# A change to a kernel

A Trainium2 kernel in Tile for eight cores. Each change is traced through the code before it is run; then its result is given, and at the end why.

## The reference

~~~python
import numpy as np
import jax
import jax.numpy as jnp
def _softmax(x, axis=-1):
    return jax.nn.softmax(x, axis=axis)
def _gelu(x):
    return jax.nn.gelu(x, approximate=True)
def _silu(x):
    return jax.nn.silu(x)
def _sigmoid(x):
    return jax.nn.sigmoid(x)
def _layernorm(x, axis=-1, eps=1e-05):
    m = jnp.mean(x, axis=axis, keepdims=True)
    v = jnp.var(x, axis=axis, keepdims=True)
    return (x - m) / jnp.sqrt(v + eps)
def _scatter_add(tgt, idx, src, axis=0):
    return tgt.at[idx].add(src)
def _segment_sum(src, seg, n):
    return jax.ops.segment_sum(src, seg, n)
kernel_name = 'mk_prb_d1_jaxref_r4_09bffb'
def setup_float32(seed: int=0):
    np.random.seed(seed)
    _w = jnp.asarray
    def _L0_attn_setup():
        import jax, jax.numpy as jnp
        import numpy as np
        import math
        N_EMBD = 512
        N_HEADS = 16
        HEAD_DIM = N_EMBD // N_HEADS
        CTX = 512
        def alibi_bias(seq_len: int, n_heads: int) -> jnp.ndarray:
            i = jnp.arange(seq_len)[:, None]
            j = jnp.arange(seq_len)[None, :]
            pos = jnp.where(j <= i, (j - i).astype(jnp.float32), 0.0)
            slopes = 2.0 ** (-8.0 / jnp.arange(1, n_heads + 1, dtype=jnp.float32))
            return slopes[:, None, None] * pos[None, :, :]
        def causal_mask(seq_len: int) -> jnp.ndarray:
            i = jnp.arange(seq_len)[:, None]
            j = jnp.arange(seq_len)[None, :]
            return jnp.where(j > i, -jnp.inf, 0.0).astype(jnp.float32)
        key = jax.random.key(0)
        k_x, k_qkv, k_o = jax.random.split(key, 3)
        scale = 1.0 / math.sqrt(N_EMBD)
        x = jax.random.normal(k_x, (2, CTX, N_EMBD), dtype=jnp.float32)
        W_qkv = jax.random.normal(k_qkv, (N_EMBD, 3 * N_EMBD), dtype=jnp.float32) * scale
        W_o = jax.random.normal(k_o, (N_EMBD, N_EMBD), dtype=jnp.float32) * scale
        return {'x': x, 'W_qkv': W_qkv, 'W_o': W_o}
    _L0_attn_in = _L0_attn_setup()
    def _L0_ffn_setup():
        import jax, jax.numpy as jnp
        import numpy as np
        B, S, H, E = (4, 512, 512, 8)
        key = jax.random.key(0)
        k_x, k_wg, k_w, k_b = jax.random.split(key, 4)
        x = jax.random.normal(k_x, (B, S, H), dtype=jnp.float32)
        wg = jax.random.normal(k_wg, (H, E), dtype=jnp.float32) * (1.0 / np.sqrt(H))
        W = jax.random.normal(k_w, (E, H, H), dtype=jnp.float32) * (1.0 / np.sqrt(H))
        b = jax.random.normal(k_b, (E, H), dtype=jnp.float32) * 0.01
        return {'x': x, 'wg': wg, 'W': W, 'b': b}
    _L0_ffn_in = _L0_ffn_setup()
    _d = {'L0_attn_x': _L0_attn_in['x'], 'L0_attn_W_qkv': _L0_attn_in['W_qkv'], 'L0_attn_W_o': _L0_attn_in['W_o'], 'L0_ffn_wg': _L0_ffn_in['wg'], 'L0_ffn_W': _L0_ffn_in['W'], 'L0_ffn_b': _L0_ffn_in['b']}
    _x0 = _d['L0_attn_x']
    _d['L0_attn_x'] = jax.random.normal(jax.random.fold_in(jax.random.key(0), 1), (2, 2048, 512), dtype=_x0.dtype)
    del _x0
    return _d
def reference_float32(L0_attn_x, L0_attn_W_qkv, L0_attn_W_o, L0_ffn_wg, L0_ffn_W, L0_ffn_b):
    def _L0_attn_ref(x, W_qkv, W_o):
        import jax, jax.numpy as jnp
        import numpy as np
        import math
        N_EMBD = 512
        N_HEADS = 16
        HEAD_DIM = N_EMBD // N_HEADS
        CTX = 512
        def alibi_bias(seq_len: int, n_heads: int) -> jnp.ndarray:
            i = jnp.arange(seq_len)[:, None]
            j = jnp.arange(seq_len)[None, :]
            pos = jnp.where(j <= i, (j - i).astype(jnp.float32), 0.0)
            slopes = 2.0 ** (-8.0 / jnp.arange(1, n_heads + 1, dtype=jnp.float32))
            return slopes[:, None, None] * pos[None, :, :]
        def causal_mask(seq_len: int) -> jnp.ndarray:
            i = jnp.arange(seq_len)[:, None]
            j = jnp.arange(seq_len)[None, :]
            return jnp.where(j > i, -jnp.inf, 0.0).astype(jnp.float32)
        bsz, seq_len, n_embd = x.shape
        qkv = jnp.einsum('bsd,de->bse', x, W_qkv)
        q, k, v = jnp.split(qkv, 3, axis=-1)
        def to_heads(t):
            return t.reshape(bsz, seq_len, N_HEADS, HEAD_DIM).transpose(0, 2, 1, 3)
        q, k, v = (to_heads(q), to_heads(k), to_heads(v))
        attn = jnp.einsum('bhqd,bhkd->bhqk', q, k) / math.sqrt(HEAD_DIM)
        attn = attn + alibi_bias(seq_len, N_HEADS)[None] + causal_mask(seq_len)[None, None]
        attn = jax.nn.softmax(attn, axis=-1)
        y = jnp.einsum('bhqk,bhkd->bhqd', attn, v)
        y = y.transpose(0, 2, 1, 3).reshape(bsz, seq_len, n_embd)
        return jnp.einsum('bsd,de->bse', y, W_o)
    def _L0_ffn_ref(x, wg, W, b):
        import jax, jax.numpy as jnp
        import numpy as np
        B, S, H, E = (4, 512, 512, 8)
        Bv, Sv, Hv = x.shape
        Ev = W.shape[0]
        xt = x.reshape(-1, Hv)
        logits = xt @ wg
        probs = jax.nn.softmax(logits, axis=-1)
        idx = jnp.argmax(probs, axis=-1)
        gate = jnp.take_along_axis(probs, idx[:, None], axis=1)
        onehot = jax.nn.one_hot(idx, Ev, dtype=x.dtype)
        expert_out = jnp.einsum('nh,eoh->neo', xt, W) + b[None, :, :]
        combine = onehot * gate
        out = jnp.einsum('ne,neo->no', combine, expert_out)
        return out.reshape(Bv, Sv, Hv)
    x = L0_attn_x
    xn = _layernorm(x, axis=-1)
    x = x + _L0_attn_ref(xn, L0_attn_W_qkv, L0_attn_W_o) + _L0_ffn_ref(xn, L0_ffn_wg, L0_ffn_W, L0_ffn_b)
    return x
_drawn_inputs = setup_float32
def setup_float32(seed=0):
    import zlib
    import numpy as np
    out = dict(_drawn_inputs(seed))
    spreads = {}
    factors = {'L0_ffn_b': 8.0}
    for name, (base, spread) in spreads.items():
        noise = np.random.default_rng([zlib.crc32(name.encode()), seed]).standard_normal(out[name].shape)
        drawn = base * np.exp(spread * noise) if base else spread * noise
        out[name] = jnp.asarray(drawn.astype(out[name].dtype))
    for name, factor in factors.items():
        out[name] = (out[name] * factor).astype(out[name].dtype)
    return out
def setup_inputs():
    return {k: jnp.asarray(v).astype(jnp.bfloat16) for k, v in setup_float32(0).items()}
def reference(**inputs):
    out = reference_float32(**{k: v.astype(jnp.float32) for k, v in inputs.items()})
    return jax.tree.map(lambda v: v.astype(jnp.bfloat16), out)
~~~

## The kernel

This version passes the check below.

~~~python
import math
import ml_dtypes
import numpy as np
import concourse.bass as bass
import concourse.tile as tile
from concourse import mybir
dt = mybir.dt
BF, F32 = dt.bfloat16, dt.float32
AF = mybir.ActivationFunctionType
ALU = mybir.AluOpType
AX = mybir.AxisListType
G8 = [list(range(8))]
NR = 12
def input_shard_spec():
    return {"L0_ffn_W": (("core_a", "core_b", "hbm"), None, None)}
def _bf(a):
    return np.asarray(a, np.float32).astype(ml_dtypes.bfloat16)
def _pieces(v):
    out, r = [], np.float64(np.float32(v))
    for _ in range(3):
        p = np.float64(_bf(r).astype(np.float32))
        out.append(p)
        r = r - p
    return out
def _alibi_tables():
    t = np.zeros((4, 4, 2, NR, 2048), np.float32)
    pos = np.arange(2048)
    blk, loc = (pos // 128) * 128, pos % 128
    for hc in range(4):
        for half in range(2):
            for z in range(2):
                h = 4 * hc + half + 2 * z
                slope = np.float32(2.0) ** np.float32(-8.0 / (h + 1))
                s = _pieces(slope)
                q, k = t[hc, half, z], t[hc, 2 + half, z]
                for r in range(3):
                    k[r], q[r] = blk, s[r]
                    k[3 + r], q[3 + r] = loc, s[r]
                    k[6 + r], q[6 + r] = s[r], -blk
                    k[9 + r], q[9 + r] = s[r], -loc
    return _bf(t)
def kernel(tc: tile.TileContext, ins: dict, outs: list) -> None:
    nc = tc.nc
    x, wqkv, wo = ins["L0_attn_x"], ins["L0_attn_W_qkv"], ins["L0_attn_W_o"]
    wg, we, eb = ins["L0_ffn_wg"], ins["L0_ffn_W"], ins["L0_ffn_b"]
    out = outs[0]
    P = 128
    tabs = nc.inline_tensor(_alibi_tables(), name="alibi_tabs")
    mk = np.zeros((P, 4), np.float32)
    r = np.arange(P) // 32
    sc = 1.0 / math.sqrt(32.0)
    mk[:, 0] = (r % 2 == 0) * sc
    mk[:, 1] = (r % 2 == 1) * sc
    mk[:, 2] = r % 2 == 0
    mk[:, 3] = r % 2 == 1
    mkd = nc.inline_tensor(mk, name="rowmask")
    cz = np.zeros((P, 448), np.float32)
    rr = np.arange(64)
    for z in (0, 64):
        cz[z + rr, rr] = 1.0
        cz[z + rr, 128 + 64 + rr] = 1.0
        cz[z : z + 64, 256:320] = np.where(rr[None, :] < rr[:, None], -1e30, 0.0)
        cz[z : z + 64, 320:448] = np.where(np.arange(128)[None, :] < 64 + rr[:, None], -1e30, 0.0)
    czd = nc.inline_tensor(_bf(cz), name="causal")
    from contextlib import ExitStack
    with ExitStack() as st:
        cst = st.enter_context(tc.sbuf_pool(name="cst", bufs=1))
        xin = st.enter_context(tc.sbuf_pool(name="xin", bufs=2))
        wk = st.enter_context(tc.sbuf_pool(name="wk", bufs=4))
        sm = st.enter_context(tc.sbuf_pool(name="sm", bufs=4))
        pp = st.enter_context(tc.sbuf_pool(name="pp", bufs=6))
        ps_s = st.enter_context(tc.psum_pool(name="ps_s", bufs=2))
        ps_a = st.enter_context(tc.psum_pool(name="ps_a", bufs=1))
        ps_o = st.enter_context(tc.psum_pool(name="ps_o", bufs=2))
        pid = nc.sync.partition_id()
        pida = nc.scalar.partition_id()
        pidt = nc.tensor.partition_id()
        b4 = (pidt // 4) * 4
        xo = cst.tile([P, 4, 512], BF, name="xo")
        xv = x[bass.ds(pid // 4, 1), :, :].rearrange("b (g j p) d -> j p (b g) d", j=4, p=P)
        for g in range(4):
            nc.sync.dma_start(
                out=xo[:, g : g + 1, :], in_=xv[bass.ds(pid % 4, 1), :, g : g + 1, :].rearrange("a p g d -> (a p) g d")
            )
        ident = cst.tile([P, P], BF, name="ident")
        nc.gpsimd.memset(ident[:], 0.0)
        nc.gpsimd.affine_select(
            out=ident[:], in_=ident[:], compare_op=ALU.not_equal, fill=1.0,
            base=0, pattern=[[-1, P]], channel_multiplier=1,
        )
        wq = cst.tile([P, 4, 3, P], BF, name="wq")
        wv = wqkv[:, :].rearrange("(k p) (s c) -> p k s c", p=P, s=3)
        for s in range(3):
            nc.scalar.dma_start(out=wq[:, :, s, :], in_=wv[:, :, s, bass.ds((pida % 4) * P, P)])
        msk = cst.tile([P, 4], F32, name="msk")
        nc.scalar.dma_start(out=msk[:], in_=mkd[:, :])
        cau = cst.tile([P, 448], BF, name="cau")
        nc.scalar.dma_start(out=cau[:], in_=czd[:, :])
        tab = [cst.tile([P, 2048], BF, name=f"tab{i}") for i in range(4)]
        for i in range(4):
            (nc.vector if i % 2 else nc.gpsimd).memset(tab[i][:].bitcast(dt.uint32), 0)
            for z in range(2):
                base = 64 * z + (32 if i % 2 == 0 else 0)
                nc.scalar.dma_start(
                    out=tab[i][base : base + NR, :],
                    in_=tabs[bass.ds(pida % 4, 1), i, z, :, :].rearrange("a r n -> (a r) n"),
                )
        wet = cst.tile([P, 4, 512], BF, name="wet")
        nc.sync.dma_start(out=wet[:], in_=we[0, :, :].rearrange("(t p) h -> p t h", p=P))
        wgt = cst.tile([P, 4, 8], BF, name="wgt")
        nc.sync.dma_start(out=wgt[:], in_=wg[:, :].rearrange("(k p) e -> p k e", p=P))
        ebt = cst.tile([8, 512], BF, name="ebt")
        nc.sync.dma_start(out=ebt[:], in_=eb[:, :])
        wot = cst.tile([P, 4, 512], BF, name="wot")
        nc.sync.dma_start(out=wot[:], in_=wo[:, :].rearrange("(k p) o -> p k o", p=P))
        nhalf = cst.tile([P, 4], F32, name="nhalf")
        nc.gpsimd.memset(nhalf[:], -0.5)
        def transpose4(src, dst, cp):
            pt = ps_o.tile([P, 4, P], BF, name="pt", tag="o")
            for k in range(4):
                nc.tensor.transpose(out=pt[:, k, :], in_=src[:, k * P : (k + 1) * P], identity=ident[:])
            cp(dst, pt[:])
        vcopy = lambda o, i: nc.vector.tensor_copy(o, i)
        scopy = lambda o, i: nc.scalar.copy(o, i)
        QT = [[cst.tile([P, 512], BF, name=f"q{g}{h}") for h in range(2)] for g in range(4)]
        KT = [[cst.tile([P, 512], BF, name=f"k{g}{h}") for h in range(2)] for g in range(4)]
        VT = [cst.tile([P, 4, 4, 33], BF, name=f"v{g}") for g in range(4)]
        for g in range(4):
            nc.gpsimd.memset(VT[g][:, :, :, 32:33], 1.0)
        xno = cst.tile([P, 4, 512], BF, name="xno")
        xoT = [cst.tile([P, 4, P], BF, name=f"xoT{g}") for g in range(4)]
        XA = [cst.tile([P, 4, 8, P], BF, name=f"XA{g}") for g in range(4)]
        mv = cst.tile([P, 4, 2], F32, name="mv")
        rs = cst.tile([P, 4], F32, name="rs")
        def norm(i):
            bs = sm.tile([P, 6], F32, name="bs")
            nc.vector.bn_stats(out=bs[:], in_=xo[:, i, :])
            nc.vector.bn_aggr(out=mv[:, i, :], in_=bs[:])
            ve = sm.tile([P, 1], F32, name="ve")
            nc.vector.tensor_scalar_add(ve[:], mv[:, i, 1:2], 1e-5)
            nc.gpsimd.tensor_tensor(out=rs[:, i : i + 1], in0=ve[:], in1=nhalf[:, 0:1], op=ALU.pow)
            nm = sm.tile([P, 1], F32, name="nm")
            nc.vector.scalar_tensor_tensor(
                out=nm[:], in0=mv[:, i, 0:1], scalar=-1.0, in1=rs[:, i : i + 1], op0=ALU.mult, op1=ALU.mult
            )
            nc.vector.tensor_scalar(
                out=xno[:, i, :], in0=xo[:, i, :], scalar1=rs[:, i : i + 1], scalar2=nm[:], op0=ALU.mult, op1=ALU.add
            )
            transpose4(xno[:, i, :], xoT[i][:], scopy)
            with tc.collective(replica_groups=G8, shared_outs=[XA[i][:]], sems=1) as cc:
                (recv,) = cc.sems
                inc = cc.remote_dma_broadcast_einops(
                    XA[i][:], xoT[i][:], remote_sem=recv, repeat="R p k c -> S p k R c"
                )
                cc.wait_inc(recv, inc, acquire=[XA[i][:]])
        def prep(g):
            for s, dst in ((0, QT[g]), (1, KT[g])):
                ps = ps_o.tile([P, 512], F32, name="pqk", tag="o")
                for k in range(4):
                    nc.tensor.matmul(
                        ps[:], wq[:, k, s, :], XA[g][:, k, bass.ds(b4, 4), :], start=(k == 0), stop=(k == 3)
                    )
                    yield 512
                for h in range(2):
                    nc.vector.scalar_tensor_tensor(
                        out=dst[h][:], in0=ps[:], scalar=msk[:, 2 * s + h : 2 * s + h + 1],
                        in1=tab[2 * s + h][:, g * 512 : (g + 1) * 512], op0=ALU.mult, op1=ALU.add,
                    )
            ps = ps_o.tile([P, 4, 4, 32], F32, name="pv", tag="o")
            for i in range(4):
                for k in range(4):
                    nc.tensor.matmul(
                        ps[:, i, :, :], XA[g][:, k, bass.ds(b4 + i, 1), :].rearrange("p a c -> p (a c)"), wq[:, k, 2, :],
                        start=(k == 0), stop=(k == 3),
                    )
                yield 512
            (scopy if g == 0 else vcopy)(VT[g][:, :, :, 0:32], ps[:])
        zer = cst.tile([P, 264], BF, name="zer")
        nc.gpsimd.memset(zer[:], 0.0)
        yT = [cst.tile([P, 2, 512], BF, name=f"yT{g}") for g in range(4)]
        class Attn:
            def __init__(self, t):
                self.t, self.g, self.c0 = t, t // 2, (t % 2) * 256
                self.units = [(t, 0), (t, 1)] + [(m, h) for m in range(t) for h in range(2)]
                self.P = {}
                self.acc = None
            def qk(self, n):
                m, half = self.units[n]
                diag = m == self.t
                g, c0 = self.g, self.c0
                S = ps_s.tile([P, 2, 512], F32, name="S")
                for j in range(2):
                    kb = 2 * m + j
                    q0 = 128 if diag and j else 0
                    for hh in range(2):
                        z = slice(64 * hh, 64 * hh + 64)
                        nc.tensor.matmul(
                            S[:, hh, j * 256 : j * 256 + 256 - q0],
                            KT[kb // 4][half][z, (kb % 4) * P : (kb % 4 + 1) * P],
                            QT[g][half][z, c0 + q0 : c0 + 256],
                            start=True, stop=not diag, skip_group_check=diag,
                        )
                    if diag:
                        for lo, n_, c in ((0, 64, 256), (128, 128, 320)):
                            for hh in range(2):
                                z = slice(64 * hh, 64 * hh + 64)
                                nc.tensor.matmul(
                                    S[:, hh, j * 256 : j * 256 + n_], cau[z, lo : lo + 128], cau[z, c : c + n_],
                                    start=False, stop=(lo > 0), skip_group_check=True,
                                )
                w = 384 if diag else 512
                Pt = pp.tile([P, 2, 512], BF, name="Pt")
                nc.scalar.activation(Pt[:, :, 0:w], S[:, :, 0:w], AF.Exp)
                self.P[n] = Pt
            def pv(self, n):
                m, half = self.units[n]
                diag = m == self.t
                if self.acc is None:
                    self.acc = [ps_a.tile([P, 2, 4, 33], F32, name=f"acc{z}") for z in range(2)]
                    for z in range(2):
                        zs = slice(64 * z, 64 * z + 64)
                        nc.tensor.matmul(
                            self.acc[z][:], zer[zs, 0:P], zer[zs, :], start=True, stop=False, skip_group_check=True
                        )
                Pt = self.P.pop(n)
                for j in range(2):
                    kb = 2 * m + j
                    for hh in range(2):
                        head = half + 2 * hh
                        for qb in range(1 if diag and j else 0, 2):
                            c = 256 + (qb - 1) * P if diag and j else j * 256 + qb * P
                            for z in range(2):
                                zs = slice(64 * z, 64 * z + 64)
                                nc.tensor.matmul(
                                    self.acc[z][:, qb, head, :], Pt[zs, hh, c : c + P], VT[kb // 4][zs, kb % 4, head, :],
                                    start=False, stop=(n == len(self.units) - 1), skip_group_check=True,
                                )
            def norm(self):
                acc = self.acc
                o1 = wk.tile([P, 2, 4, 33], F32, name="o1", bufs=2)
                nc.vector.tensor_copy(o1[:], acc[1][:])
                o0 = wk.tile([P, 2, 4, 33], F32, name="o0", bufs=2)
                nc.vector.tensor_tensor(out=o0[:], in0=acc[0][:], in1=o1[:], op=ALU.add)
                rec = sm.tile([P, 2, 4, 1], F32, name="rec")
                nc.vector.reciprocal(rec[:], o0[:, :, :, 32:33])
                self.y = wk.tile([P, 2, 4, 32], BF, name="y")
                nc.vector.tensor_tensor(
                    out=self.y[:], in0=o0[:, :, :, 0:32], in1=rec[:].to_broadcast([P, 2, 4, 32]), op=ALU.mult
                )
            def trans(self):
                pt = ps_o.tile([P, 2, P], BF, name="pty", tag="o")
                for qb in range(2):
                    nc.tensor.transpose(
                        out=pt[:, qb, :], in_=self.y[:, qb, :, :].rearrange("p h d -> p (h d)"), identity=ident[:]
                    )
                for d in range(2):
                    nc.vector.tensor_copy(
                        yT[self.g][:, d, self.c0 : self.c0 + 256], pt[:].rearrange("p a b -> p (a b)")
                    )
        Wall = cst.tile([P, 8, 2048], BF, name="Wall")
        wT = cst.tile([P, 4, 512], BF, name="wT")
        acc_m = cst.tile([P, 4, 512], F32, name="acc_m")
        comb = cst.tile([P, 4, 8], F32, name="comb")
        combT = cst.tile([8, 512], BF, name="combT")
        def share_w():
            for tt in range(4):
                transpose4(wet[:, tt, :], wT[:, :, tt * P : (tt + 1) * P], vcopy)
                yield 512
            with tc.collective(replica_groups=G8, shared_outs=[Wall[:]], sems=1) as cc:
                (recv,) = cc.sems
                inc = cc.remote_dma_broadcast_einops(
                    Wall[:], wT[:].rearrange("p k o -> p (k o)"), remote_sem=recv, repeat="R p f -> S p R f"
                )
                cc.wait_inc(recv, inc, acquire=[Wall[:]])
        iota8 = cst.tile([P, 8], F32, name="iota8")
        nc.gpsimd.iota(iota8[:], pattern=[[1, 8]], base=0, channel_multiplier=0, allow_small_or_imprecise_dtypes=True)
        ones = cst.tile([P, P], BF, name="ones")
        nc.gpsimd.memset(ones[:], 1.0)
        def route():
            sg = ps_o.tile([P, 8], F32, name="sg", tag="o")
            for k in range(4):
                nc.tensor.matmul(sg[:], ones[:], wgt[:, k, :], start=(k == 0), stop=(k == 3))
            sgs = sm.tile([P, 8], F32, name="sgs", bufs=1)
            nc.vector.tensor_copy(sgs[:], sg[:])
            nmean = sm.tile([P, 4], F32, name="nmean", bufs=1)
            nc.vector.tensor_scalar_mul(nmean[:], mv[:, :, 0], -1.0)
            lg = sm.tile([P, 4, 8], F32, name="lg", bufs=1)
            mx = sm.tile([P, 4, 8], F32, name="mx", bufs=1)
            ix = sm.tile([P, 4, 8], dt.uint32, name="ix", bufs=1)
            ixf = sm.tile([P, 4], F32, name="ixf", bufs=1)
            ssum = sm.tile([P, 4], F32, name="ssum", bufs=1)
            for i in range(4):
                xr = wk.tile([P, 4, P], BF, name="xr")
                transpose4(xo[:, i, :], xr[:], vcopy)
                yield 512
                pl = ps_o.tile([P, 8], F32, name="pl", tag="o")
                for k in range(4):
                    nc.tensor.matmul(pl[:], xr[:, k, :], wgt[:, k, :], start=(k == 0), stop=(k == 3))
                nc.vector.scalar_tensor_tensor(
                    out=lg[:, i, :], in0=sgs[:], scalar=nmean[:, i : i + 1], in1=pl[:], op0=ALU.mult, op1=ALU.add
                )
                nc.vector.tensor_scalar_mul(lg[:, i, :], lg[:, i, :], rs[:, i : i + 1])
                nc.vector.max(out=mx[:, i, :], in_=lg[:, i, :])
                nc.vector.max_index(out=ix[:, i, :], in_max=mx[:, i, :], in_values=lg[:, i, :])
            nmx = sm.tile([P, 4, 1], F32, name="nmx", bufs=1)
            nc.vector.tensor_copy(ixf[:], ix[:, :, 0])
            nc.vector.tensor_copy(nmx[:], mx[:, :, 0:1])
            nc.vector.tensor_tensor(out=lg[:], in0=lg[:], in1=nmx[:].to_broadcast([P, 4, 8]), op=ALU.subtract)
            el = sm.tile([P, 4, 8], F32, name="el", bufs=1)
            nc.scalar.activation(el[:], lg[:], AF.Exp)
            nc.vector.reduce_sum(out=ssum[:], in_=el[:], axis=AX.X)
            gate = sm.tile([P, 4], F32, name="gate", bufs=1)
            nc.vector.reciprocal(gate[:], ssum[:])
            cb = sm.tile([P, 8], BF, name="cb")
            for i in range(4):
                nc.vector.tensor_scalar(
                    out=comb[:, i, :], in0=iota8[:], scalar1=ixf[:, i : i + 1], scalar2=gate[:, i : i + 1],
                    op0=ALU.is_equal, op1=ALU.mult,
                )
                cb = sm.tile([P, 8], BF, name="cb")
                nc.vector.tensor_copy(cb[:], comb[:, i, :])
                pt = ps_o.tile([8, P], BF, name="ptc", tag="o")
                nc.tensor.transpose(out=pt[:], in_=cb[:], identity=ident[:])
                nc.vector.tensor_copy(combT[:, i * P : (i + 1) * P], pt[:])
                yield 128
        def moe(i):
            for e in range(8):
                ps = ps_o.tile([P, 512], F32, name="pm", tag="o")
                for k in range(4):
                    nc.tensor.matmul(
                        ps[:], xoT[i][:, k, :], Wall[:, e, k * 512 : (k + 1) * 512],
                        start=(k == 0), stop=(k == 3),
                    )
                    yield 512
                nc.vector.scalar_tensor_tensor(
                    out=acc_m[:, i, :], in0=ps[:], scalar=comb[:, i, e : e + 1],
                    in1=(xo[:, i, :] if e == 0 else acc_m[:, i, :]), op0=ALU.mult, op1=ALU.add,
                )
        ov = out[:, :, :].rearrange("b (g j p) d -> g p b j d", j=4, p=P)
        yrs = [None] * 4
        def exchange(g):
            yr = yrs[g] = wk.tile([P, 8, P], BF, name=f"yr{g}", bufs=1)
            with tc.collective(replica_groups=G8, shared_outs=[yr[:]], sems=1) as cc:
                (recv,) = cc.sems
                inc = cc.remote_dma_broadcast_einops(
                    yr[:], yT[g][:].rearrange("p b (j f) -> p (b j) f", j=4), remote_sem=recv, rearrange="R p S f -> S p R f"
                )
                cc.wait_inc(recv, inc, acquire=[yr[:]])
        def finish(g):
            yr = yrs[g]
            ps = ps_o.tile([P, 512], F32, name="pwo", tag="o")
            nc.tensor.matmul(ps[:], combT[:, g * P : (g + 1) * P], ebt[:], start=True, stop=False)
            for q in range(4):
                nc.tensor.matmul(
                    ps[:], yr[:, bass.ds(b4 + q, 1), :].rearrange("p a c -> p (a c)"), wot[:, q, :],
                    start=False, stop=(q == 3),
                )
                yield 512
            og = wk.tile([P, 512], BF, name=f"og{g}", bufs=1)
            nc.vector.tensor_tensor(out=og[:], in0=ps[:], in1=acc_m[:, g, :], op=ALU.add)
            oa = wk.tile([P, 8, 512], BF, name="oa", bufs=2)
            with tc.collective(replica_groups=G8, shared_outs=[oa[:]], sems=1) as cc:
                (recv,) = cc.sems
                inc = cc.remote_dma_broadcast_einops(oa[:], og[:], remote_sem=recv, repeat="R p f -> S p R f")
                cc.wait_inc(recv, inc, acquire=[oa[:]])
            for b in range(2):
                nc.sync.dma_start(out=ov[g, :, b, :, :], in_=oa[:, 4 * b : 4 * b + 4, :])
        def mark(name):
            done.add(name)
            yield 0
        done = set()
        for i in range(4):
            norm(i)
        for _ in prep(0):
            pass
        def chain():
            yield from prep(1)
            done.add("prep1")
            yield from share_w()
            yield from prep(2)
            done.add("prep2")
            yield from route()
            yield from prep(3)
            done.add("prep3")
            yield from moe(0)
            yield from moe(1)
            yield from finish(0)
            yield from moe(2)
            yield from finish(1)
            yield from moe(3)
        work = chain()
        rate = [2100, 2100, 1500, 1500, 2600, 2600, 2600, 2600]
        debt = 0
        def fill(cols, until=None):
            nonlocal debt
            debt += cols
            while debt > 0 or (until and until not in done):
                c = next(work, None)
                if c is None:
                    debt = 0
                    break
                debt -= c
        ats = [Attn(t) for t in range(8)]
        seq = [(a, n) for a in ats for n in range(len(a.units))]
        with tc.manual_schedule(engines={mybir.EngineType.PE}):
            pend = None
            for i in range(0, len(seq) + 2, 2):
                for d in range(2):
                    if i + d < len(seq):
                        a, n = seq[i + d]
                        a.qk(n)
                    if i + d >= 2:
                        a, n = seq[i + d - 2]
                        a.pv(n)
                if i >= 2:
                    a, n = seq[i - 1]
                    if n == len(a.units) - 1:
                        a.norm()
                        pend = a
                nxt = seq[i + 2] if i + 2 < len(seq) else None
                if i < len(seq):
                    fill(rate[seq[i][0].t], until=f"prep{nxt[0].g}" if nxt and nxt[1] == 0 and nxt[0].t % 2 == 0 else None)
                if pend is not None:
                    pend.trans()
                    if pend.t % 2:
                        exchange(pend.g)
                    pend = None
            for _ in work:
                pass
            for g in (2, 3):
                for _ in finish(g):
                    pass
~~~

## The check

Each version is built for the chip and then run in the instruction-level simulator with its race detector on. The run must end, and the outputs must be finite and agree with the reference within bounds. A version can fail by a data race, a semaphore race, a deadlock, NaN or inf, wrong values, a read of memory that it has not written, or a refusal by the build. The simulator fills memory that was never written with NaN and refuses most reads of bytes that still belong to an earlier tile. Tile gives a tile its slot at its first write; tiles of one tag take their slots in the order in which the code first writes them, while other ready work may be reordered; a deadlock over slots is found when the kernel is built.

## Change 1, to the kernel above

~~~diff
--- before.py
+++ after.py
@@ -54,14 +54,8 @@
     mk[:, 2] = r % 2 == 0
     mk[:, 3] = r % 2 == 1
     mkd = nc.inline_tensor(mk, name="rowmask")
-    cz = np.zeros((P, 448), np.float32)
-    rr = np.arange(64)
-    for z in (0, 64):
-        cz[z + rr, rr] = 1.0
-        cz[z + rr, 128 + 64 + rr] = 1.0
-        cz[z : z + 64, 256:320] = np.where(rr[None, :] < rr[:, None], -1e30, 0.0)
-        cz[z : z + 64, 320:448] = np.where(np.arange(128)[None, :] < 64 + rr[:, None], -1e30, 0.0)
-    czd = nc.inline_tensor(_bf(cz), name="causal")
+    tri = np.where(np.arange(P)[None, :] < np.arange(P)[:, None], 0.0, 3.0e38)
+    czd = nc.inline_tensor(_bf(tri), name="causal")
     from contextlib import ExitStack
     with ExitStack() as st:
         cst = st.enter_context(tc.sbuf_pool(name="cst", bufs=1))
@@ -76,26 +70,34 @@
         pida = nc.scalar.partition_id()
         pidt = nc.tensor.partition_id()
         b4 = (pidt // 4) * 4
+        xl = cst.tile([P, 4, 512], BF, name="xl")
+        xlv = x[bass.ds(pid // 4, 1), 0:512, :].rearrange("b (i p) d -> p (b i) d", p=P)
         xo = cst.tile([P, 4, 512], BF, name="xo")
-        xv = x[bass.ds(pid // 4, 1), :, :].rearrange("b (g j p) d -> j p (b g) d", j=4, p=P)
-        for g in range(4):
-            nc.sync.dma_start(
-                out=xo[:, g : g + 1, :], in_=xv[bass.ds(pid % 4, 1), :, g : g + 1, :].rearrange("a p g d -> (a p) g d")
-            )
+        xv = x[bass.ds(pid // 4, 1), :, :].rearrange("b (g z j c) d -> j (b z) c g d", z=2, j=4, c=64)
+        wq = cst.tile([P, 4, 3, P], BF, name="wq")
+        wv = wqkv[:, :].rearrange("(k p) (s c) -> p k s c", p=P, s=3)
+        def load_own(g):
+            for z in range(2):
+                nc.sync.dma_start(
+                    out=xo[64 * z : 64 * z + 64, g, :],
+                    in_=xv[bass.ds(pid % 4, 1), z, :, g, :].rearrange("a c d -> (a c) d"),
+                )
+        nc.sync.dma_start(out=xl[:, 0, :], in_=xlv[:, 0, :])
+        nc.sync.dma_start(out=xl[:, 1, :], in_=xlv[:, 1, :])
+        for s in range(3):
+            nc.scalar.dma_start(out=wq[:, :, s, :], in_=wv[:, :, s, bass.ds((pida % 4) * P, P)])
+        load_own(1)
+        nc.sync.dma_start(out=xl[:, 2:4, :], in_=xlv[:, 2:4, :])
+        for g in (2, 3, 0):
+            load_own(g)
         ident = cst.tile([P, P], BF, name="ident")
         nc.gpsimd.memset(ident[:], 0.0)
         nc.gpsimd.affine_select(
             out=ident[:], in_=ident[:], compare_op=ALU.not_equal, fill=1.0,
             base=0, pattern=[[-1, P]], channel_multiplier=1,
         )
-        wq = cst.tile([P, 4, 3, P], BF, name="wq")
-        wv = wqkv[:, :].rearrange("(k p) (s c) -> p k s c", p=P, s=3)
-        for s in range(3):
-            nc.scalar.dma_start(out=wq[:, :, s, :], in_=wv[:, :, s, bass.ds((pida % 4) * P, P)])
         msk = cst.tile([P, 4], F32, name="msk")
         nc.scalar.dma_start(out=msk[:], in_=mkd[:, :])
-        cau = cst.tile([P, 448], BF, name="cau")
-        nc.scalar.dma_start(out=cau[:], in_=czd[:, :])
         tab = [cst.tile([P, 2048], BF, name=f"tab{i}") for i in range(4)]
         for i in range(4):
             (nc.vector if i % 2 else nc.gpsimd).memset(tab[i][:].bitcast(dt.uint32), 0)
@@ -105,14 +107,20 @@
                     out=tab[i][base : base + NR, :],
                     in_=tabs[bass.ds(pida % 4, 1), i, z, :, :].rearrange("a r n -> (a r) n"),
                 )
+        cau = cst.tile([P, P], BF, name="cau")
+        nc.scalar.dma_start(out=cau[:], in_=czd[:, :])
         wet = cst.tile([P, 4, 512], BF, name="wet")
         nc.sync.dma_start(out=wet[:], in_=we[0, :, :].rearrange("(t p) h -> p t h", p=P))
         wgt = cst.tile([P, 4, 8], BF, name="wgt")
         nc.sync.dma_start(out=wgt[:], in_=wg[:, :].rearrange("(k p) e -> p k e", p=P))
-        ebt = cst.tile([8, 512], BF, name="ebt")
-        nc.sync.dma_start(out=ebt[:], in_=eb[:, :])
+        ebt = cst.tile([P, 512], BF, name="ebt")
+        nc.gpsimd.memset(ebt[:], 0.0)
+        nc.sync.dma_start(out=ebt[0:8, :], in_=eb[:, :])
         wot = cst.tile([P, 4, 512], BF, name="wot")
         nc.sync.dma_start(out=wot[:], in_=wo[:, :].rearrange("(k p) o -> p k o", p=P))
+        warm = sm.tile([P, 1], F32, name="warm", bufs=1)
+        nc.gpsimd.memset(warm[:], 0.0)
+        nc.scalar.activation(warm[:], warm[:], AF.Exp)
         nhalf = cst.tile([P, 4], F32, name="nhalf")
         nc.gpsimd.memset(nhalf[:], -0.5)
         def transpose4(src, dst, cp):
@@ -129,59 +137,73 @@
             nc.gpsimd.memset(VT[g][:, :, :, 32:33], 1.0)
         xno = cst.tile([P, 4, 512], BF, name="xno")
         xoT = [cst.tile([P, 4, P], BF, name=f"xoT{g}") for g in range(4)]
-        XA = [cst.tile([P, 4, 8, P], BF, name=f"XA{g}") for g in range(4)]
+        XL = [cst.tile([P, 4, 256], BF, name=f"XL{z}") for z in range(2)]
+        XA = [None] + [cst.tile([P, 8, 8, 64], BF, name=f"XA{g}") for g in range(1, 4)]
         mv = cst.tile([P, 4, 2], F32, name="mv")
         rs = cst.tile([P, 4], F32, name="rs")
-        def norm(i):
+        mvl = cst.tile([P, 4, 2], F32, name="mvl")
+        rsl = cst.tile([P, 4], F32, name="rsl")
+        def stats(src, mv, rs, i):
             bs = sm.tile([P, 6], F32, name="bs")
-            nc.vector.bn_stats(out=bs[:], in_=xo[:, i, :])
+            nc.vector.bn_stats(out=bs[:], in_=src[:, i, :])
             nc.vector.bn_aggr(out=mv[:, i, :], in_=bs[:])
             ve = sm.tile([P, 1], F32, name="ve")
             nc.vector.tensor_scalar_add(ve[:], mv[:, i, 1:2], 1e-5)
             nc.gpsimd.tensor_tensor(out=rs[:, i : i + 1], in0=ve[:], in1=nhalf[:, 0:1], op=ALU.pow)
+        def apply(src, mv, rs, i, dst):
             nm = sm.tile([P, 1], F32, name="nm")
             nc.vector.scalar_tensor_tensor(
                 out=nm[:], in0=mv[:, i, 0:1], scalar=-1.0, in1=rs[:, i : i + 1], op0=ALU.mult, op1=ALU.mult
             )
             nc.vector.tensor_scalar(
-                out=xno[:, i, :], in0=xo[:, i, :], scalar1=rs[:, i : i + 1], scalar2=nm[:], op0=ALU.mult, op1=ALU.add
+                out=dst, in0=src[:, i, :], scalar1=rs[:, i : i + 1], scalar2=nm[:], op0=ALU.mult, op1=ALU.add
             )
-            transpose4(xno[:, i, :], xoT[i][:], scopy)
+        def share_x(i):
             with tc.collective(replica_groups=G8, shared_outs=[XA[i][:]], sems=1) as cc:
                 (recv,) = cc.sems
                 inc = cc.remote_dma_broadcast_einops(
-                    XA[i][:], xoT[i][:], remote_sem=recv, repeat="R p k c -> S p k R c"
+                    XA[i][:], xoT[i][:].rearrange("p k (z c) -> p (k z) c", z=2), remote_sem=recv,
+                    repeat="R p k c -> S p k R c",
                 )
                 cc.wait_inc(recv, inc, acquire=[XA[i][:]])
-        def prep(g):
+        def qk_in(g, k, z):
+            if g == 0:
+                return XL[z][:, k, :]
+            if z is None:
+                return XA[g][:, 2 * k : 2 * k + 2, bass.ds(b4, 4), :].rearrange("p z r c -> p z (r c)")
+        def v_in(g, k, i):
+            z, h = i // 2, i % 2
+            if g == 0:
+                return XL[z][:, k, h * P : (h + 1) * P]
+            return XA[g][:, 2 * k + z, bass.ds(b4 + 2 * h, 2), :].rearrange("p r c -> p (r c)")
+        def prep(g, z=None):
+            lo, n = (0, 512) if z is None else (256 * z, 256)
             for s, dst in ((0, QT[g]), (1, KT[g])):
-                ps = ps_o.tile([P, 512], F32, name="pqk", tag="o")
+                ps = ps_o.tile([P, n], F32, name="pqk", tag="o")
+                for k in range(4):
+                    nc.tensor.matmul(ps[:], wq[:, k, s, :], qk_in(g, k, z), start=(k == 0), stop=(k == 3))
+                    yield n
+                for h in range(2):
+                    nc.vector.scalar_tensor_tensor(
+                        out=dst[h][:, lo : lo + n], in0=ps[:], scalar=msk[:, 2 * s + h : 2 * s + h + 1],
+                        in1=tab[2 * s + h][:, g * 512 + lo : g * 512 + lo + n], op0=ALU.mult, op1=ALU.add,
+                    )
+            ps = ps_o.tile([P, n // P, 4, 32], F32, name="pv", tag="o")
+            for i in range(n // P):
                 for k in range(4):
                     nc.tensor.matmul(
-                        ps[:], wq[:, k, s, :], XA[g][:, k, bass.ds(b4, 4), :], start=(k == 0), stop=(k == 3)
-                    )
-                    yield 512
-                for h in range(2):
-                    nc.vector.scalar_tensor_tensor(
-                        out=dst[h][:], in0=ps[:], scalar=msk[:, 2 * s + h : 2 * s + h + 1],
-                        in1=tab[2 * s + h][:, g * 512 : (g + 1) * 512], op0=ALU.mult, op1=ALU.add,
-                    )
-            ps = ps_o.tile([P, 4, 4, 32], F32, name="pv", tag="o")
-            for i in range(4):
-                for k in range(4):
-                    nc.tensor.matmul(
-                        ps[:, i, :, :], XA[g][:, k, bass.ds(b4 + i, 1), :].rearrange("p a c -> p (a c)"), wq[:, k, 2, :],
-                        start=(k == 0), stop=(k == 3),
+                        ps[:, i, :, :], v_in(g, k, lo // P + i), wq[:, k, 2, :], start=(k == 0), stop=(k == 3)
                     )
                 yield 512
-            (scopy if g == 0 else vcopy)(VT[g][:, :, :, 0:32], ps[:])
+            nc.vector.tensor_copy(VT[g][:, lo // P : (lo + n) // P, :, 0:32], ps[:])
         zer = cst.tile([P, 264], BF, name="zer")
         nc.gpsimd.memset(zer[:], 0.0)
-        yT = [cst.tile([P, 2, 512], BF, name=f"yT{g}") for g in range(4)]
+        yT = [cst.tile([P, 2, 4, 2, 64], BF, name=f"yT{g}") for g in range(4)]
         class Attn:
             def __init__(self, t):
                 self.t, self.g, self.c0 = t, t // 2, (t % 2) * 256
-                self.units = [(t, 0), (t, 1)] + [(m, h) for m in range(t) for h in range(2)]
+                others = [(m, h) for m in range(t) for h in range(2)]
+                self.units = others[0:2] + [(t, 0), (t, 1)] + others[2:]
                 self.P = {}
                 self.acc = None
             def qk(self, n):
@@ -198,19 +220,16 @@
                             S[:, hh, j * 256 : j * 256 + 256 - q0],
                             KT[kb // 4][half][z, (kb % 4) * P : (kb % 4 + 1) * P],
                             QT[g][half][z, c0 + q0 : c0 + 256],
-                            start=True, stop=not diag, skip_group_check=diag,
+                            start=True, stop=True,
                         )
-                    if diag:
-                        for lo, n_, c in ((0, 64, 256), (128, 128, 320)):
-                            for hh in range(2):
-                                z = slice(64 * hh, 64 * hh + 64)
-                                nc.tensor.matmul(
-                                    S[:, hh, j * 256 : j * 256 + n_], cau[z, lo : lo + 128], cau[z, c : c + n_],
-                                    start=False, stop=(lo > 0), skip_group_check=True,
-                                )
                 w = 384 if diag else 512
                 Pt = pp.tile([P, 2, 512], BF, name="Pt")
                 nc.scalar.activation(Pt[:, :, 0:w], S[:, :, 0:w], AF.Exp)
+                if diag:
+                    dg = Pt[:].rearrange("p h (j c) -> p h j c", j=2)[:, :, :, 0:P]
+                    nc.vector.tensor_tensor(
+                        out=dg, in0=dg, in1=cau[:].unsqueeze(1).unsqueeze(1).to_broadcast([P, 2, 2, P]), op=ALU.min
+                    )
                 self.P[n] = Pt
             def pv(self, n):
                 m, half = self.units[n]
@@ -253,15 +272,16 @@
                     nc.tensor.transpose(
                         out=pt[:, qb, :], in_=self.y[:, qb, :, :].rearrange("p h d -> p (h d)"), identity=ident[:]
                     )
+                z = self.t % 2
                 for d in range(2):
                     nc.vector.tensor_copy(
-                        yT[self.g][:, d, self.c0 : self.c0 + 256], pt[:].rearrange("p a b -> p (a b)")
+                        yT[self.g][:, d, :, z, :], pt[:].rearrange("p a (h c) -> p (a h) c", c=64)
                     )
         Wall = cst.tile([P, 8, 2048], BF, name="Wall")
         wT = cst.tile([P, 4, 512], BF, name="wT")
         acc_m = cst.tile([P, 4, 512], F32, name="acc_m")
         comb = cst.tile([P, 4, 8], F32, name="comb")
-        combT = cst.tile([8, 512], BF, name="combT")
+        combT = cst.tile([P, 512], BF, name="combT")
         def share_w():
             for tt in range(4):
                 transpose4(wet[:, tt, :], wT[:, :, tt * P : (tt + 1) * P], vcopy)
@@ -276,6 +296,8 @@
         nc.gpsimd.iota(iota8[:], pattern=[[1, 8]], base=0, channel_multiplier=0, allow_small_or_imprecise_dtypes=True)
         ones = cst.tile([P, P], BF, name="ones")
         nc.gpsimd.memset(ones[:], 1.0)
+        cb = cst.tile([P, 4, P], BF, name="cb")
+        nc.gpsimd.memset(cb[:], 0.0)
         def route():
             sg = ps_o.tile([P, 8], F32, name="sg", tag="o")
             for k in range(4):
@@ -311,16 +333,14 @@
             nc.vector.reduce_sum(out=ssum[:], in_=el[:], axis=AX.X)
             gate = sm.tile([P, 4], F32, name="gate", bufs=1)
             nc.vector.reciprocal(gate[:], ssum[:])
-            cb = sm.tile([P, 8], BF, name="cb")
             for i in range(4):
                 nc.vector.tensor_scalar(
                     out=comb[:, i, :], in0=iota8[:], scalar1=ixf[:, i : i + 1], scalar2=gate[:, i : i + 1],
                     op0=ALU.is_equal, op1=ALU.mult,
                 )
-                cb = sm.tile([P, 8], BF, name="cb")
-                nc.vector.tensor_copy(cb[:], comb[:, i, :])
-                pt = ps_o.tile([8, P], BF, name="ptc", tag="o")
-                nc.tensor.transpose(out=pt[:], in_=cb[:], identity=ident[:])
+                nc.vector.tensor_copy(cb[:, i, 0:8], comb[:, i, :])
+                pt = ps_o.tile([P, P], BF, name="ptc", tag="o")
+                nc.tensor.transpose(out=pt[:], in_=cb[:, i, :], identity=ident[:])
                 nc.vector.tensor_copy(combT[:, i * P : (i + 1) * P], pt[:])
                 yield 128
         def moe(i):
@@ -336,14 +356,14 @@
                     out=acc_m[:, i, :], in0=ps[:], scalar=comb[:, i, e : e + 1],
                     in1=(xo[:, i, :] if e == 0 else acc_m[:, i, :]), op0=ALU.mult, op1=ALU.add,
                 )
-        ov = out[:, :, :].rearrange("b (g j p) d -> g p b j d", j=4, p=P)
+        ov = out[:, :, :].rearrange("b (g z j c) d -> g z c b j d", z=2, j=4, c=64)
         yrs = [None] * 4
         def exchange(g):
             yr = yrs[g] = wk.tile([P, 8, P], BF, name=f"yr{g}", bufs=1)
             with tc.collective(replica_groups=G8, shared_outs=[yr[:]], sems=1) as cc:
                 (recv,) = cc.sems
                 inc = cc.remote_dma_broadcast_einops(
-                    yr[:], yT[g][:].rearrange("p b (j f) -> p (b j) f", j=4), remote_sem=recv, rearrange="R p S f -> S p R f"
+                    yr[:], yT[g][:].rearrange("p b j z c -> p (b j) (z c)"), remote_sem=recv, rearrange="R p S f -> S p R f"
                 )
                 cc.wait_inc(recv, inc, acquire=[yr[:]])
         def finish(g):
@@ -364,16 +384,48 @@
                 inc = cc.remote_dma_broadcast_einops(oa[:], og[:], remote_sem=recv, repeat="R p f -> S p R f")
                 cc.wait_inc(recv, inc, acquire=[oa[:]])
             for b in range(2):
-                nc.sync.dma_start(out=ov[g, :, b, :, :], in_=oa[:, 4 * b : 4 * b + 4, :])
-        def mark(name):
-            done.add(name)
-            yield 0
+                for z in range(2):
+                    nc.sync.dma_start(
+                        out=ov[g, z, :, b, :, :], in_=oa[64 * z : 64 * z + 64, 4 * b : 4 * b + 4, :]
+                    )
         done = set()
-        for i in range(4):
-            norm(i)
-        for _ in prep(0):
-            pass
+        def tr_local(i):
+            xn = wk.tile([P, 512], BF, name="xnl", bufs=2)
+            apply(xl, mvl, rsl, i, xn[:])
+            transpose4(xn[:], XL[i // 2][:, :, (i % 2) * P : (i % 2 + 1) * P], scopy)
+        def tr_own(i):
+            apply(xo, mv, rs, i, xno[:, i, :])
+            transpose4(xno[:, i, :], xoT[i][:], scopy if i == 1 else vcopy)
+            if i:
+                share_x(i)
+        ats = [Attn(t) for t in range(8)]
+        E = mybir.EngineType
+        with tc.manual_schedule(engines={E.PE, E.DVE, E.Activation}):
+            stats(xl, mvl, rsl, 0)
+            stats(xl, mvl, rsl, 1)
+            tr_local(0)
+            stats(xo, mv, rs, 1)
+            tr_local(1)
+            for _ in prep(0, 0):
+                pass
+            tr_own(1)
+            stats(xl, mvl, rsl, 2)
+            stats(xl, mvl, rsl, 3)
+            ats[0].qk(0)
+            ats[0].qk(1)
+            tr_local(2)
+            tr_local(3)
+            ats[0].pv(0)
+            ats[0].pv(1)
+            ats[0].norm()
+            for _ in prep(0, 1):
+                pass
+            ats[0].trans()
         def chain():
+            for i in (2, 3, 0):
+                stats(xo, mv, rs, i)
+                tr_own(i)
+                yield 512
             yield from prep(1)
             done.add("prep1")
             yield from share_w()
@@ -400,8 +452,7 @@
                     debt = 0
                     break
                 debt -= c
-        ats = [Attn(t) for t in range(8)]
-        seq = [(a, n) for a in ats for n in range(len(a.units))]
+        seq = [(a, n) for a in ats[1:] for n in range(len(a.units))]
         with tc.manual_schedule(engines={mybir.EngineType.PE}):
             pend = None
             for i in range(0, len(seq) + 2, 2):
~~~

### Trace

**1. Hunks, in order.**
- Constants: `cz` becomes `tri` [128,128], 0 where column < row and 3.0e38 elsewhere.
- Loads: new `xl` (512 tokens of the core's batch); `xo` is loaded in 64-partition halves with a (g z j c) token order; `wq` moves earlier.
- `cau` becomes [P,128]; `ebt` becomes [P,512], zeroed and then loaded; `warm` is added.
- `XL` replaces `XA[0]`; `XA[1..3]` become [P,8,8,64]; `norm` splits into `stats`, `apply` and `share_x`.
- `prep(g, z)` gains half blocks; `yT` becomes [P,2,4,2,64]; the order of `units` changes.
- `qk`: the mask matmuls go and a DVE `min` on `Pt` replaces them.
- `combT`/`cb` are padded to 128; `ov` and the stores are re-cut.
- A first block under manual schedule on PE, DVE and Activation runs tile 0; the main loop starts at `ats[1:]`.

**2. Mask direction and coverage.** Does `min` hit exactly the future keys? S rows are keys p and columns are queries. For j=0 columns 0:256 are queries 0..255 against key block 2m, so the triangle is columns 0:128. For j=1, q0=128 puts queries 128..255 at columns 256:384. The view `"p h (j c) -> p h j c", j=2` cut to `0:P` gives columns 0:128 and 256:384. Entry (p,c) is 0 exactly when c<p, meaning key after query. All 384 columns that the Exp reads were written. In `pv`, diag j=1 uses only qb=1 with c=256. Coverage matches.

**3. Magnitude before the mask.** Can Exp overflow? The tables give slope*(k−q). Head h=15 has slope 2^(-0.5)=0.707; k−q=127 adds 89.8, and exp passes fp32's limit near 88.7. So +inf can appear in masked entries of `Pt`. The next step on those bytes is `op=ALU.min` with 0, giving 0; a multiply would have given NaN. For c>=p the bias is ≤0, so values stay ordinary, and 3.0e38 is below bf16's largest finite value. `pv` reads `Pt` only after the in-place write. The stated test is on finite outputs; whether a transient inf is itself rejected is not settled by the printed lines. This stays as a residual risk.

**4. PSUM groups in S.** Each hh owns a 2 KiB bank of `S` [P,2,512]. The j=1 matmul with `start=True` clears the bits of the whole bank but not the data, as the Trainium skill's PSUM page states. No later matmul adds onto j=0 columns, because the mask matmuls are gone. The two row halves (partitions 0:64 and 64:128) write different banks. No collision follows.

**5. Own tokens and broadcast.** Partition 64z+c of `xo[:, g]` holds token 512g+256z+64j+c. `xoT` viewed as `p (k z) c` is [P,8,64]; the repeat puts it in `XA[g][p, 2k+z, R, c]`. `qk_in` for k=0 takes rows 0:2, R from b4 for 4: order z, r, c, i.e. 2*4*64=512 consecutive tokens. For k=3 rows 6:8, last inside 8. `v_in` with i=3: z=1, h=1, `ds(b4+2,2)`, 128 tokens from 384; the largest row index is 4+2+1=7. In bounds. `XA[0]` is None; g==0 always takes `XL`, and `share_x` runs only under `if i:`.

**6. Half preps of g=0.** `prep(0,0)`: n=256, writes QT/KT columns 0:256 and V blocks 0:2. `ats[0]` reads c0=0 and kb 0,1 only, all written. `prep(0,1)`: lo=256, V indices 2,3, `XL[1]` from `tr_local(2)` and `tr_local(3)`. It precedes the main loop, where `ats[1]` reads columns 256:512. Closed.

**7. Size-one merges.** `"b (g z j c) d -> j (b z) c g d"` joins b (size 1) with z although b's stride is not 2*256*512; `xlv` does the same with `(b i)` on a 512-token slice. The older `(b g)` merged by stride. A size-one dimension adds no address, so the result is expressible; whether the builder insists on matching strides is not printed. A small build risk remains.

**8. Unit order and waits.** t=1: units (0,0),(0,1),(1,0),(1,1); t=7 has 16. All counts are even, so each tile begins at an even i. At i=2, `nxt`=seq[4] is t=2, n=0, forcing `prep1` before QT[1] is read. t=4 and t=6 force prep2 and prep3 likewise. `stop` falls on the last unit; the accumulation is seeded by the `zer` matmul when `acc` is None.

**9. First block's deadlock test.** Tag "o" has two slots. PE order: two local transposes, Q, K and V of half 0, own transpose 1, later local transposes 2 and 3, then half 1, then `pty`. Each slot's reader comes earlier on ACT or DVE than anything needing the slot's reuse: Q's slot waits on the first `scopy`, K's on the second, V's on Q's two DVE reads, own 1's on K's reads. The two S tiles take both ps_s slots; Exp and `min` precede `tr_local(2)` on ACT and DVE. Beside operands written earlier, `pv(0)` needs only those. `norm` frees `acc0`/`acc1` before t=1. `y` is written before `trans`. No backward edge is found. The collective's internal engine choice is not printed.

**10. Output path.** `pt` as `(a h) c` gives j=2a+h, 64 tokens each, into `yT[:, d, :, z, :]`. `exchange` views (b j) destinations by (z c)=128, matching `xo`. Tiles t=0 and t=1 fill z=0 and z=1 before `exchange(0)` at odd t. Stores use partitions 64z:64z+64 to `ov[g,z,:,b]`, [64,4,512] both sides.

**11. Padding.** `cb` is zeroed, columns 0:8 filled; the transpose writes all 128 rows of `combT`. `ebt` rows 8..127 are zero. The 128-deep product equals the former 8-deep one. `route` runs after stats 1, 2, 3 and 0, so `mv` and `rs` are complete.

**12. Space.** cst is 151,344 bytes, wk 41,088, pp 12,288, sm about 1,200: roughly 206,000 against about 208 KiB. PSUM: 4+2+2 = 8 banks. It fits.

**13. Weighing.** No certain fault was met. The riskiest access is the in-place `min` on `Pt`, closed by `in1=cau[:]...op=ALU.min`, which sends even inf to 0. What is left is a possible objection to the transient inf and the size-one merges. The forecast is that the version passes.

Verdict before the run: it passes the check (chance of passing: 70 in 100).

### Result

The version produced NaN or inf.

~~~text
concourse.bass_interp.WorkerFailure: Worker process crashed during simulation: 4 (exit code 1), 8 (exit code 1)
Worker 4 raised bass_rust.NonfiniteError: dt.float32@S_325_set:[[1024, 128], [512, 2], [1, 384]]_acted has 1 nonfinite elements, 0.0010172526041666665%
(The other workers' errors are in this exception's `raised`, and on stderr.)
~~~

## Trying a fix

Step 3 found this: the Exp runs before the `min`. The named pattern, 128 by 2 by 384 of `S`, is the diagonal unit's Exp; its one nonfinite element of 98304 is the stated 0.0010172526%. A uniform negative bias must keep every exponent below 88.7 and cancels in `norm`.

~~~diff
--- before.py
+++ after.py
@@ -124,4 +124,6 @@
         nhalf = cst.tile([P, 4], F32, name="nhalf")
         nc.gpsimd.memset(nhalf[:], -0.5)
+        shift = cst.tile([P, 1], F32, name="shift")
+        nc.gpsimd.memset(shift[:], -24.0)
         def transpose4(src, dst, cp):
             pt = ps_o.tile([P, 4, P], BF, name="pt", tag="o")
@@ -225,5 +227,5 @@
                 w = 384 if diag else 512
                 Pt = pp.tile([P, 2, 512], BF, name="Pt")
-                nc.scalar.activation(Pt[:, :, 0:w], S[:, :, 0:w], AF.Exp)
+                nc.scalar.activation(Pt[:, :, 0:w], S[:, :, 0:w], AF.Exp, bias=shift[:])
                 if diag:
                     dg = Pt[:].rearrange("p h (j c) -> p h j c", j=2)[:, :, :, 0:P]
~~~

The largest table term, 89.8, becomes 65.8, which leaves about 22.9 for the scaled query-key product. Every unit carries the same factor exp(-24), in the numerators and in the ones column alike, so `rec` removes it, and sums near 1e-11 are ordinary floats. The new tile takes a few bytes of the roughly 7,000 left. The main risk is a later fault in the new first block or in the re-cut exchanges, which this stop may have hidden. Chance of passing: 85 in 100.

The patched version passed the check.

The pass confirms that the shift removes the overflow at its source, so the patch cures the fault for the check; the patched version was not run on a chip. It keeps the DVE mask and gives up no part of the change. The forecast's "sums near 1e-11" is too narrow: a head with slope 2^-8 sums hundreds of keys and reaches about 1e-8, which is harmless. No later fault showed.

## Why change 1 failed

The rule that decides is the check's own: a version fails by NaN or inf, and the message shows this applied to the Exp's own result, whether or not the inf would reach an output. Before the change, the `cau` matmuls added -1e30 in PSUM, so no future key reached the Exp with a positive bias.

By the code, `cau` holds 0 at those entries, so `min` turns +inf, or any large positive value, into 0 before `pv` reads `Pt`. The Trainium skill's page "ScalarE: Activation LUTs" gives +Inf for an input of +Inf; the inputs here are finite.

On a chip. Only the checker objects to this; by the code and the pages no harm to the result on a chip follows (not run).

The trace in hindsight. Step 3 had the cause and let it go. It wrote "whether a transient inf is itself rejected is not settled by the printed lines". Its sentence that the stated test is on finite outputs read the check too narrowly: beside "the outputs must be finite", the check lists "NaN or inf" as a failure of its own, apart from "wrong values" and not limited to outputs. Step 13 repeated the error by offering `min` as the closing line, although `min` runs after the Exp that already produced the inf.

Step 3 also left the crossing at "can". Distances 126 and 127 give 89.1 and 89.8, so both exceed the limit on bias alone in every diagonal 128-block of head 15. A pass needed the q·k term to pull every one of them down, and no line of the kernel ensures that.

Step 7's stride-merge doubt came to nothing: the patched version keeps those views and passed. Step 12's cst total is slightly off: the listed tiles add to 151,280 bytes unpadded, or 151,360 with each rounded up to 32 bytes, not 151,344. The conclusion about fit is unaffected.

To carry over. When a causal mask moves from before Exp to after it, bound the largest unmasked score, bias included, against exp's fp32 limit of about 88.7. Under a check that rejects inf on the way, a later `min` to 0 does not excuse it.
